# A change to a kernel

A Trainium2 kernel in Tile for eight cores. Each change is traced through the code before it is run; then its result is given, and at the end why.

## The reference

~~~python
import numpy as np
import jax
import jax.numpy as jnp
def _softmax(x, axis=-1):
    return jax.nn.softmax(x, axis=axis)
def _gelu(x):
    return jax.nn.gelu(x, approximate=True)
def _silu(x):
    return jax.nn.silu(x)
def _sigmoid(x):
    return jax.nn.sigmoid(x)
def _layernorm(x, axis=-1, eps=1e-5):
    m = jnp.mean(x, axis=axis, keepdims=True)
    v = jnp.var(x, axis=axis, keepdims=True)
    return (x - m) / jnp.sqrt(v + eps)
def _scatter_add(tgt, idx, src, axis=0):
    return tgt.at[idx].add(src)
def _segment_sum(src, seg, n):
    return jax.ops.segment_sum(src, seg, n)
kernel_name = 'mk_adj_resnorm_d2_adj_64_948a06'
def setup_float32(seed: int = 0):
    np.random.seed(seed)
    _w = jnp.asarray
    def _rec_inputs():
        import jax
        import jax.numpy as jnp
        _gk = jax.random.key(0)
        x = -0.006082 + 1.001 * jax.random.normal(jax.random.fold_in(_gk, 1), (128, 128, 64), jnp.float32)
        _w = (1.0 + jnp.arange(128, dtype=jnp.float32)) ** -0.5
        _w = _w / _w.mean()
        _pij = jnp.clip(0.0625 * _w[:, None] * _w[None, :], 0.0, 1.0)
        _a = jax.random.uniform(jax.random.fold_in(_gk, 2), (128, 128, 128)) < _pij
        _a = jnp.logical_or(_a, jnp.swapaxes(_a, -1, -2))
        _a = jnp.logical_or(_a, jnp.eye(128, dtype=bool))
        _af = _a.astype(jnp.float32)
        _af = _af * jax.random.uniform(jax.random.fold_in(_gk, 3), (128, 128, 128), jnp.float32, 0.05, 4.42607)
        adj = _af
        return x, adj
    x, adj = _rec_inputs()
    def _L0_gnn_setup():
        import jax, jax.numpy as jnp
        import numpy as np
        key = jax.random.key(0)
        ks = jax.random.split(key, 6)
        B, N, F, H, O = (2, 512, 64, 192, 64)
        x = jax.random.normal(ks[0], (B, N, F), dtype=jnp.float32)
        adj = jax.random.normal(ks[1], (B, N, N), dtype=jnp.float32)
        W1 = jax.random.normal(ks[2], (2 * F, H), dtype=jnp.float32) * (1.0 / np.sqrt(2 * F))
        b1 = jax.random.normal(ks[3], (H,), dtype=jnp.float32) * 0.02
        W2 = jax.random.normal(ks[4], (H, O), dtype=jnp.float32) * (1.0 / np.sqrt(H))
        b2 = jax.random.normal(ks[5], (O,), dtype=jnp.float32) * 0.02
        return {'x': x, 'adj': adj, 'W1': W1, 'b1': b1, 'W2': W2, 'b2': b2}
    _L0_gnn_all = _L0_gnn_setup()
    _L0_gnn_in = {k: v for k, v in _L0_gnn_all.items() if k in ('W1', 'b1', 'W2', 'b2', )}
    del _L0_gnn_all
    def _L1_gnn_setup():
        import jax, jax.numpy as jnp
        import numpy as np
        B, N, H = (4, 4096, 64)
        key = jax.random.key(0)
        ks = jax.random.split(key, 12)
        s = 1.0 / np.sqrt(H)
        h = jax.random.normal(ks[0], (B, N, H), dtype=jnp.float32)
        A = jax.random.uniform(ks[1], (B, N, N), dtype=jnp.float32)
        W1 = jax.random.normal(ks[2], (H, H), dtype=jnp.float32) * s
        b1 = jnp.zeros((H,), dtype=jnp.float32)
        W2 = jax.random.normal(ks[3], (H, H), dtype=jnp.float32) * s
        b2 = jnp.zeros((H,), dtype=jnp.float32)
        W_ih = jax.random.normal(ks[4], (3 * H, H), dtype=jnp.float32) * s
        b_ih = jnp.zeros((3 * H,), dtype=jnp.float32)
        W_hh = jax.random.normal(ks[5], (3 * H, H), dtype=jnp.float32) * s
        b_hh = jnp.zeros((3 * H,), dtype=jnp.float32)
        return {'h': h, 'A': A, 'W1': W1, 'b1': b1, 'W2': W2, 'b2': b2, 'W_ih': W_ih, 'b_ih': b_ih, 'W_hh': W_hh, 'b_hh': b_hh}
    _L1_gnn_all = _L1_gnn_setup()
    _L1_gnn_in = {k: v for k, v in _L1_gnn_all.items() if k in ('W1', 'b1', 'W2', 'b2', 'W_ih', 'b_ih', 'W_hh', 'b_hh', )}
    del _L1_gnn_all
    return {
        "x": x,
        "adj": adj,
        "L0_gnn_W1": _L0_gnn_in["W1"],
        "L0_gnn_b1": _L0_gnn_in["b1"],
        "L0_gnn_W2": _L0_gnn_in["W2"],
        "L0_gnn_b2": _L0_gnn_in["b2"],
        "L1_gnn_W1": _L1_gnn_in["W1"],
        "L1_gnn_b1": _L1_gnn_in["b1"],
        "L1_gnn_W2": _L1_gnn_in["W2"],
        "L1_gnn_b2": _L1_gnn_in["b2"],
        "L1_gnn_W_ih": _L1_gnn_in["W_ih"],
        "L1_gnn_b_ih": _L1_gnn_in["b_ih"],
        "L1_gnn_W_hh": _L1_gnn_in["W_hh"],
        "L1_gnn_b_hh": _L1_gnn_in["b_hh"],
    }
def reference_float32(x, adj, L0_gnn_W1, L0_gnn_b1, L0_gnn_W2, L0_gnn_b2, L1_gnn_W1, L1_gnn_b1, L1_gnn_W2, L1_gnn_b2, L1_gnn_W_ih, L1_gnn_b_ih, L1_gnn_W_hh, L1_gnn_b_hh):
    import jax
    import jax.numpy as jnp
    def _L0_gnn_ref(x, adj, W1, b1, W2, b2):
        import jax, jax.numpy as jnp
        import numpy as np
        F = x.shape[-1]
        mask = (adj > 0.0).astype(x.dtype)
        W1a, W1b = (W1[:F], W1[F:])
        xj_proj = x @ W1a
        diff = x[:, :, None, :] - x[:, None, :, :]
        h = jax.nn.relu(xj_proj[:, :, None, :] + diff @ W1b + b1)
        hm = jnp.einsum('bjkh,bjk->bjh', h, mask)
        deg = jnp.sum(mask, axis=-1)
        return hm @ W2 + deg[..., None] * b2
    def _L1_gnn_ref(h, A, W1, b1, W2, b2, W_ih, b_ih, W_hh, b_hh):
        import jax, jax.numpy as jnp
        import numpy as np
        B, N, H = (4, 4096, 64)
        m = jax.nn.relu(jnp.einsum('bnh,hk->bnk', h, W1) + b1)
        m = jax.nn.relu(jnp.einsum('bnh,hk->bnk', m, W2) + b2)
        msg = jax.nn.relu(jnp.einsum('bij,bjh->bih', A, m))
        gi = jnp.einsum('bnh,gh->bng', msg, W_ih) + b_ih
        gh = jnp.einsum('bnh,gh->bng', h, W_hh) + b_hh
        i_r, i_z, i_n = jnp.split(gi, 3, axis=-1)
        h_r, h_z, h_n = jnp.split(gh, 3, axis=-1)
        r = jax.nn.sigmoid(i_r + h_r)
        z = jax.nn.sigmoid(i_z + h_z)
        n = jnp.tanh(i_n + r * h_n)
        return (1.0 - z) * n + z * h
    x = _layernorm(x + _L0_gnn_ref(x, adj, L0_gnn_W1, L0_gnn_b1, L0_gnn_W2, L0_gnn_b2), axis=-1)
    x = _layernorm(x + _L1_gnn_ref(x, adj, L1_gnn_W1, L1_gnn_b1, L1_gnn_W2, L1_gnn_b2, L1_gnn_W_ih, L1_gnn_b_ih, L1_gnn_W_hh, L1_gnn_b_hh), axis=-1)
    return x
_drawn_inputs = setup_float32
def setup_float32(seed=0):
    import zlib
    import numpy as np
    out = dict(_drawn_inputs(seed))
    spreads = {'L1_gnn_b1': (0.0, 0.1),
     'L1_gnn_b2': (0.0, 0.1),
     'L1_gnn_b_ih': (0.0, 0.8),
     'L1_gnn_b_hh': (0.0, 0.8)}
    factors = {'L0_gnn_b1': 3.024}
    for name, (base, spread) in spreads.items():
        noise = np.random.default_rng([zlib.crc32(name.encode()), seed]).standard_normal(out[name].shape)
        drawn = base * np.exp(spread * noise) if base else spread * noise
        out[name] = jnp.asarray(drawn.astype(out[name].dtype))
    for name, factor in factors.items():
        out[name] = (out[name] * factor).astype(out[name].dtype)
    return out
def setup_inputs():
    return {k: jnp.asarray(v).astype(jnp.bfloat16) for k, v in setup_float32(0).items()}
def reference(**inputs):
    out = reference_float32(**{k: v.astype(jnp.float32) for k, v in inputs.items()})
    return jax.tree.map(lambda v: v.astype(jnp.bfloat16), out)
~~~

## The kernel

This version passes the check below.

~~~python
import concourse.bass as bass
from concourse import mybir
from concourse.masks import make_identity
from contextlib import ExitStack
from types import SimpleNamespace
F32 = mybir.dt.float32
BF = mybir.dt.bfloat16
ALU = mybir.AluOpType
ACTF = mybir.ActivationFunctionType
NB = 16
SIZES = (2, 4, 4, 4, 2)
STARTS = (0, 2, 6, 10, 14)
NG = len(SIZES)
GM = max(SIZES)
LSIZES = (4, 4, 4, 3, 1)
LSTARTS = (0, 4, 8, 12, 15)
NL = len(LSIZES)
PG = {STARTS[g] + q: (g, q) for g in range(NG) for q in range(SIZES[g])}
H = 192
S1N = 16
S2N = 8
V2 = 96
LIMIT = V2
MAGIC = 12582912.0
UO = (0, 2, 4, 1, 3, 5)
OFF = 255.0
MAXP = ((0, 0), (0, 1), (1, 0), (1, 1), (2, 0))
ORDER0 = tuple(("p", i, a) for i in range(4) for a in range(2)) + (("o", 0), ("o", 1), ("o", 2))
ORDER = (("p", 0, 0), ("p", 2, 1), ("p", 0, 1), ("o", 0), ("p", 1, 0), ("o", 1), ("p", 1, 1), ("o", 2), ("p", 2, 0), ("p", 3, 0), ("p", 3, 1))
def input_shard_spec():
    s = ("core_a", "core_b", "hbm")
    return {"x": (s, None, None), "adj": (s, None, None)}
def kernel(tc, ins, outs):
    nc = tc.nc
    x, adj, out = ins["x"], ins["adj"], outs[0]
    SUB, MUL, ADD, MAX = ALU.subtract, ALU.mult, ALU.add, ALU.max
    es0 = ExitStack()
    es = ExitStack()
    fin = es0.enter_context(tc.tile_pool(name="fin", bufs=1))
    pool = lambda name, bufs, **kw: es.enter_context(tc.tile_pool(name=name, bufs=bufs, **kw))
    cst = es0.enter_context(tc.tile_pool(name="cst", bufs=1))
    dram = es0.enter_context(tc.tile_pool(name="dram", bufs=1, space=bass.MemoryType.DRAM))
    E = SimpleNamespace()
    E.psD = pool("psD", 4, space=bass.MemoryType.PSUM)
    E.psH = pool("psH", 1, space=bass.MemoryType.PSUM)
    E.psM = pool("psM", 3, space=bass.MemoryType.PSUM)
    E.pq = pool("pq", 9)
    E.pxp = pool("pxp", 8)
    E.rp = pool("rp", 30)
    E.oh = pool("oh", 2)
    E.grp = pool("grp", 2)
    E.grl = pool("grl", 4)
    E.sm = pool("sm", 4)
    es.enter_context(tc.manual_schedule(engines={mybir.EngineType.PE, mybir.EngineType.Activation, mybir.EngineType.DVE, mybir.EngineType.Pool}))
    adjn = cst.tile([128, NB, 128], BF, name="adjn")
    xn = cst.tile([128, NB, 65], BF, name="xn")
    wt = cst.tile([65, 2, H], BF, name="wt")
    g0 = SIZES[0]
    warm = cst.tile([128, 1], F32, name="warm")
    nc.vector.memset(warm[:], 0.0)
    nc.vector.memset(xn[:, :, 64:65], 1.0)
    nc.sync.dma_start(out=adjn[:, 0:g0, :], in_=adj[0:g0].rearrange("b j k -> j b k"))
    nc.sync.dma_start(out=xn[:, 0:g0, 0:64], in_=x[0:g0].rearrange("b n f -> n b f"))
    nc.sync.dma_start(out=wt[0:64], in_=ins["L0_gnn_W1"].rearrange("(t f) h -> f t h", t=2))
    nc.vector.memset(wt[64:65, 1, :], 0.0)
    nc.sync.dma_start(out=wt[64:65, 0, :], in_=ins["L0_gnn_b1"][None, :])
    nc.scalar.activation(out=warm[:], in_=warm[:], func=ACTF.Sigmoid)
    for a, e in ((2, 6), (6, NB)):
        nc.sync.dma_start(out=adjn[:, a:e, :], in_=adj[a:e].rearrange("b j k -> j b k"))
        nc.sync.dma_start(out=xn[:, a:e, 0:64], in_=x[a:e].rearrange("b n f -> n b f"))
    ident = cst.tile([128, 128], BF, name="ident")
    make_identity(nc, ident[:])
    uinc = cst.tile([128, 128], BF, name="uinc")
    nc.gpsimd.memset(uinc[:], 1.0)
    nc.gpsimd.affine_select(out=uinc[:], in_=uinc[:], pattern=[[1, 128]], compare_op=ALU.is_ge, fill=0.0, base=0, channel_multiplier=-1)
    iov = cst.tile([128, V2], F32, name="iov")
    nc.gpsimd.iota(iov[:], pattern=[[1, V2]], base=0, channel_multiplier=0, allow_small_or_imprecise_dtypes=True)
    ustr = cst.tile([128, 128], BF, name="ustr")
    nc.vector.tensor_tensor(out=ustr[:], in0=uinc[:], in1=ident[:], op=SUB)
    uoff = cst.tile([128, 128], BF, name="uoff")
    nc.vector.scalar_tensor_tensor(out=uoff[:], in0=ident[:], scalar=-OFF, in1=uinc[:], op0=MUL, op1=ADD)
    ones = cst.tile([128, 128], BF, name="ones")
    nc.vector.memset(ones[:], 1.0)
    offc = cst.tile([128, 1], F32, name="offc")
    nc.vector.memset(offc[:], OFF)
    w1 = cst.tile([65, 2, H], BF, name="w1")
    nident = cst.tile([128, 128], BF, name="nident")
    nc.gpsimd.tensor_scalar(out=nident[:], in0=ident[:], scalar1=-1.0, scalar2=0.0, op0=MUL, op1=ADD)
    e1 = cst.tile([128, 4, 4, 32], BF, name="e1")
    for p in range(4):
        nc.gpsimd.tensor_copy(out=e1[:, p], in_=nident[:, 32 * p:32 * p + 32][:, None, :].broadcast_to([128, 4, 32]))
    w2 = cst.tile([128, 2, 64], BF, name="w2")
    b2bc = cst.tile([128, 64], BF, name="b2bc")
    g1 = cst.tile([65, 65], BF, name="g1")
    g2 = cst.tile([65, 64], BF, name="g2")
    wih = cst.tile([65, 192], BF, name="wih")
    whh = cst.tile([65, 192], BF, name="whh")
    stks = [cst.tile([65, GM, 128], BF, name=f"stk{i}") for i in range(2)]
    cofr = cst.tile([128, GM, V2], BF, name="cofr")
    b1n = cst.tile([128, 32], BF, name="b1n")
    b1p = cst.tile([128, 32], BF, name="b1p")
    b2s = cst.tile([128, 2, 32], BF, name="b2s")
    hsb = []
    for i in range(3):
        m = cst.tile([128, 2, 256], BF, name=f"hsb{i}")
        nc.gpsimd.memset(m[:, :, H:], 0.0)
        hsb.append(m)
    x1s = []
    for i in range(2):
        t = cst.tile([128, GM, 65], BF, name=f"x1_{i}")
        nc.vector.memset(t[:, :, 64:65], 1.0)
        x1s.append(t)
    b2z = cst.tile([128, 32], BF, name="b2z")
    nc.vector.memset(b2z[:], 0.0)
    stall = cst.tile([128, 3, NB], F32, name="stall")
    live, sparse = [0], [True]
    tasks = []
    def need():
        while live[0] >= 3:
            yield
    def ps(shape, dt, name):
        live[0] += 1
        return E.psM.tile(shape, dt, name=name, tag="m")
    def free():
        live[0] -= 1
    half = cst.tile([128, GM], F32, name="half")
    nc.vector.memset(half[:], -0.5)
    nc.vector.memset(cofr[:], 0.0)
    nc.gpsimd.tensor_scalar(out=cofr[0:1], in0=iov[0:1][:, None, :].broadcast_to([1, GM, V2]), scalar1=float(S2N), scalar2=float(S1N), op0=MUL, op1=ADD)
    def late_constants():
        for t in stks:
            nc.gpsimd.memset(t[64:65], 1.0)
        iv = lambda n: ident[:].rearrange("p (s v) -> p s v", v=n)
        f32_ = cst.tile([128, 2, 32], BF, name="f32_")
        nc.gpsimd.tensor_tensor(out=f32_[:], in0=iv(32)[:, 0:2], in1=iv(32)[:, 2:4], op=ADD)
        nc.gpsimd.tensor_tensor(out=b1p[:], in0=f32_[:, 0], in1=f32_[:, 1], op=ADD)
        nc.gpsimd.tensor_scalar(out=b1n[:], in0=b1p[:], scalar1=-1.0, scalar2=0.0, op0=MUL, op1=ADD)
        nc.gpsimd.memset(b2s[:], 0.0)
        for c in range(2):
            nc.gpsimd.tensor_tensor(out=b2s[:, c, 16 * c:16 * c + 16], in0=b1p[:, 0:16], in1=b1p[:, 16:32], op=ADD)
        nc.gpsimd.memset(w2[:], 0.0)
        nc.gpsimd.memset(g1[:], 0.0)
        nc.gpsimd.memset(g1[64:65, 64:65], 1.0)
        nc.sync.dma_start(out=w2[:, 0, :], in_=ins["L0_gnn_W2"][0:128, :])
        nc.sync.dma_start(out=w2[0:64, 1, :], in_=ins["L0_gnn_W2"][128:192, :])
        nc.sync.dma_start(out=b2bc[:], in_=ins["L0_gnn_b2"][None, :].broadcast_to([128, 64]))
        nc.sync.dma_start(out=g1[0:64, 0:64], in_=ins["L1_gnn_W1"][:, :])
        nc.sync.dma_start(out=g1[64:65, 0:64], in_=ins["L1_gnn_b1"][None, :])
        nc.sync.dma_start(out=g2[0:64], in_=ins["L1_gnn_W2"][:, :])
        nc.sync.dma_start(out=g2[64:65], in_=ins["L1_gnn_b2"][None, :])
        nc.sync.dma_start(out=wih[64:65, 0:64], in_=ins["L1_gnn_b_ih"][None, 128:192])
        nc.sync.dma_start(out=wih[64:65, 64:192], in_=ins["L1_gnn_b_ih"][None, 0:128])
        nc.sync.dma_start(out=whh[64:65, :], in_=ins["L1_gnn_b_hh"][None, :])
        wstk = cst.tile([96, 2, 128], BF, name="wstk")
        nc.sync.dma_start(out=wstk[:, :, 0:64], in_=ins["L1_gnn_W_ih"].rearrange("(t p) h -> p t h", t=2))
        nc.sync.dma_start(out=wstk[:, :, 64:128], in_=ins["L1_gnn_W_hh"].rearrange("(t p) h -> p t h", t=2))
        for _ in range(24):
            yield
        yield from need()
        pw = ps([128, 2, 96], BF, "pw")
        for t in range(2):
            nc.tensor.transpose(pw[:, t, :], wstk[:, t, :], ident[0:96, 0:96])
        yield
        yield
        pwf = pw[:].rearrange("p t g -> p (t g)")
        nc.scalar.copy(wih[0:64, 64:192], pwf[0:64, 0:128])
        nc.scalar.copy(wih[0:64, 0:64], pwf[0:64, 128:192])
        nc.scalar.copy(whh[0:64, :], pwf[64:128, :])
        free()
        yield
    scr = [dram.tile([32, 4, H], BF, name=f"scr{b}") for b in range(NB)]
    outacc = fin.tile([128, NB, 64], BF, name="outacc")
    every = fin.tile([128, 8, NB, 64], BF, name="every")
    S, RPN, AE, PX, HT, R = {}, {}, {}, {}, {}, {}
    AT, MT, S1, S2, AVT, NINV, MD = {}, {}, {}, {}, {}, {}, {}
    s1n, s2n = [0] * NG, [0] * NG
    flat = lambda t: t.rearrange("p a k -> p (a k)")
    def prep_p(g):
        G, b0 = SIZES[g], STARTS[g]
        yield from need()
        pt = ps([65, GM, 128], BF, "pt")
        for q in range(G):
            nc.tensor.transpose(pt[:, q, :], xn[:, b0 + q, :], ident[:])
        yield
        xt = E.grp.tile([65, GM, 128], BF, name="xtr")
        nc.scalar.copy(xt[:, 0:G], pt[:, 0:G])
        free()
        yield
        if g == 0:
            nc.vector.scalar_tensor_tensor(out=w1[:, 0, :], in0=wt[:, 0, :], scalar=-1.0, in1=wt[:, 1, :], op0=MUL, op1=SUB)
            nc.vector.tensor_scalar(out=w1[:, 1, :], in0=wt[:, 1, :], scalar1=-1.0, scalar2=None, op0=MUL)
        else:
            yield
        for q in range(G):
            b = b0 + q
            yield from need()
            pp = ps([128, 2, H], F32, "pp")
            nc.tensor.matmul(flat(pp[:]), xt[:, q, :], flat(w1[:]), start=True, stop=True)
            yield
            s = E.pq.tile([128, 2, H], BF, name="s")
            nc.scalar.copy(s[:], pp[:])
            free()
            S[b] = s
            if g > 0:
                nc.sync.dma_start(out=scr[b][:].rearrange("v p h -> p v h"), in_=s[:, 0, :])
                px = E.pxp.tile([128, 4, H], BF, name="px")
                nc.sync.dma_start(out=px[:], in_=scr[b][:].rearrange("v p h -> v (p h)")[None].broadcast_to([4, 32, 4 * H]))
                PX[b] = px
            yield
    def rpn(g):
        for q in range(SIZES[g]):
            b = STARTS[g] + q
            rp = E.pq.tile([128, H], BF, name="rp")
            nc.gpsimd.tensor_scalar(out=rp[:], in0=S[b][:, 0, :], scalar1=0.0, scalar2=NINV[g][:, q:q + 1], op0=ALU.min, op1=MUL)
            RPN[b] = rp
            yield
    def make_s1(g, r1):
        G = SIZES[g]
        s1 = E.oh.tile([128, GM * 4, S1N, 32], BF, name="s1")
        S1[g] = s1
        r1v = r1[:, 0:G].rearrange("p q (a v) -> p (q a) v", v=32)
        for s in range(S1N):
            nc.vector.tensor_scalar(out=s1[:, 0:G * 4, s, :], in0=r1v, scalar1=float(s + 1), scalar2=None, op0=ALU.is_equal)
            s1n[g] = s + 1
            if s % 2 == 1 or g > 1:
                yield
        if g > 0:
            md = E.grl.tile([128, GM, 128], BF, name="md")
            for a in range(2):
                thr = 4.0 * sum(m[1] == a for m in MAXP)
                nc.vector.tensor_scalar(out=md[:, 0:G, 64 * a:64 * a + 64], in0=r1[:, 0:G, 64 * a:64 * a + 64], scalar1=thr, scalar2=None, op0=ALU.is_le)
            MD[g] = md
        yield
    def make_s2(g, r2):
        G = SIZES[g]
        s2 = E.oh.tile([128, GM * 6, S2N, 16], BF, name="s2")
        S2[g] = s2
        r2v = r2[:, 0:G].rearrange("p q (t v) -> p (q t) v", v=16)
        pl = g >= 2
        for s in range(S2N):
            s2n[g] = s + 1
            (nc.gpsimd if pl else nc.vector).tensor_scalar(out=s2[:, 0:G * 6, s, :], in0=r2v, scalar1=float(s + 1), scalar2=None, op0=ALU.is_equal)
            if pl:
                yield
                yield
                if s % 2:
                    yield
            elif s % 2 == 1:
                yield
    def prep_a(g):
        G, b0 = SIZES[g], STARTS[g]
        yield from need()
        pa = ps([128, GM, 128], BF, "pa")
        for q in range(G):
            nc.tensor.transpose(pa[:, q, :], adjn[:, b0 + q, :], ident[:])
        yield
        at = E.grl.tile([128, GM, 128], BF, name="at")
        mt = E.grl.tile([128, GM, 128], BF, name="mt")
        if g == 0:
            nc.vector.tensor_scalar(out=mt[:, 0:G], in0=pa[:, 0:G], scalar1=0.0, scalar2=None, op0=ALU.is_gt)
        nc.scalar.copy(at[:, 0:G], pa[:, 0:G])
        free()
        yield
        if g > 0:
            nc.vector.tensor_scalar(out=mt[:, 0:G], in0=at[:, 0:G], scalar1=0.0, scalar2=None, op0=ALU.is_gt)
            yield
        yield from need()
        pr = ps([128, GM, 128], F32, "pr")
        nc.tensor.matmul(flat(pr[:, 0:G]), uoff[:], flat(mt[:, 0:G]), start=True, stop=True)
        yield from need()
        dg = ps([128, GM], F32, "dg")
        for q in range(G):
            nc.tensor.matmul(dg[:, q:q + 1], mt[:, q, :], ones[:, 0:1], start=True, stop=True)
        yield
        r1 = E.grp.tile([128, GM, 128], BF, name="r1")
        nc.scalar.activation(out=r1[:, 0:G], in_=pr[:, 0:G], func=ACTF.Identity, bias=offc[:])
        free()
        d16 = E.sm.tile([128, GM], F32, name="d16")
        nc.vector.tensor_scalar(out=d16[:, 0:G], in0=dg[:, 0:G], scalar1=float(S1N), scalar2=None, op0=SUB)
        free()
        yield
        c1 = E.sm.tile([128, GM], F32, name="c1")
        nc.vector.tensor_scalar(out=c1[:, 0:G], in0=d16[:, 0:G], scalar1=0.0, scalar2=(S2N - 1) / 2.0, op0=MAX, op1=ADD)
        if g > 0:
            yield
        nc.vector.tensor_scalar(out=c1[:, 0:G], in0=c1[:, 0:G], scalar1=1.0 / S2N, scalar2=MAGIC, op0=MUL, op1=ADD)
        if g > 0:
            yield
        cb = E.sm.tile([128, GM], BF, name="cb")
        nc.vector.tensor_scalar(out=cb[:, 0:G], in0=c1[:, 0:G], scalar1=MAGIC, scalar2=None, op0=SUB)
        if g > 0:
            yield
            yield
        yield from need()
        se = ps([128, 3, GM], F32, "se")
        nc.tensor.matmul(se[:, 0, 0:G], ustr[:], cb[:, 0:G], start=True, stop=True)
        nc.tensor.matmul(se[:, 1, 0:G], uinc[:], cb[:, 0:G], start=True, stop=True)
        nc.tensor.matmul(se[:, 2, 0:G], ones[:], cb[:, 0:G], start=True, stop=True)
        if g <= 1:
            tasks.append((g, make_s1(g, r1)))
        yield
        if g > 0:
            yield
        st = stall[:, :, b0:b0 + G]
        nc.scalar.copy(st, se[:, :, 0:G])
        free()
        ni = E.sm.tile([128, GM], F32, name="ni")
        nc.vector.scalar_tensor_tensor(out=ni[:, 0:G], in0=cb[:, 0:G], scalar=float(S2N), in1=d16[:, 0:G], op0=MUL, op1=SUB)
        NINV[g] = ni
        yield from need()
        pn = ps([128, GM, 128], BF, "pn")
        for q in range(G):
            nc.tensor.transpose(pn[:, q, :], r1[:, q, :], ident[:])
        yield
        a0 = E.grp.tile([128, GM, V2], BF, name="a0")
        a1 = E.grp.tile([128, GM, V2], BF, name="a1")
        ib = iov[:, None, :].broadcast_to([128, G, V2])
        nc.vector.tensor_tensor(out=a0[:, 0:G], in0=ib, in1=st[:, 0, :, None].broadcast_to([128, G, V2]), op=ALU.is_ge)
        r1n = E.grp.tile([128, GM, 128], BF, name="r1n")
        nc.scalar.copy(r1n[:, 0:G], pn[:, 0:G])
        free()
        yield
        nc.vector.tensor_tensor(out=a1[:, 0:G], in0=ib, in1=st[:, 1, :, None].broadcast_to([128, G, V2]), op=ALU.is_ge)
        st8 = E.sm.tile([128, GM], BF, name="st8")
        nc.vector.tensor_scalar(out=st8[:, 0:G], in0=st[:, 0, :], scalar1=float(S2N), scalar2=None, op0=MUL)
        yield
        am = E.grl.tile([128, GM, V2], BF, name="am")
        nc.vector.tensor_tensor(out=am[:, 0:G], in0=a1[:, 0:G], in1=a0[:, 0:G], op=SUB)
        tasks.append((g, make_ae(g, am)))
        if g > 1:
            tasks.append((g, make_s1(g, r1)))
        yield
        if g > 0:
            yield
            yield
            yield
        yield from need()
        r2p = ps([128, GM, V2], F32, "r2p")
        nc.tensor.matmul(flat(r2p[:, 0:G]), ones[:], flat(cofr[:, 0:G]), start=True, stop=False, skip_group_check=True)
        for q in range(G):
            nc.tensor.matmul(r2p[:, q, :], r1n[:, q, :], am[:, q, :], start=False, stop=False, skip_group_check=True)
            nc.tensor.matmul(r2p[:, q, :], st8[:, q:q + 1].broadcast_to([128, 128]), am[:, q, :], start=False, stop=True, skip_group_check=True)
        yield
        r2 = E.grp.tile([128, GM, V2], BF, name="r2")
        nc.scalar.mul(r2[:, 0:G], r2p[:, 0:G], -1.0)
        free()
        yield
        tasks.append((g, make_s2(g, r2)))
        yield from need()
        pat = ps([V2, GM, 128], BF, "pat")
        for q in range(G):
            nc.tensor.transpose(pat[:, q, :], am[:, q, :], ident[:])
        yield
        avt = E.grl.tile([V2, GM, 128], BF, name="avt")
        nc.scalar.mul(avt[:, 0:G], pat[:, 0:G], -1.0)
        free()
        AT[g], MT[g], AVT[g] = at, mt, avt
        yield
        while any(STARTS[g] + q not in S for q in range(G)):
            yield
        tasks.append((g, rpn(g)))
    def make_ae(g, am):
        for q in range(SIZES[g]):
            ae = E.pq.tile([128, 6, S2N, 16], BF, name="ae")
            nc.gpsimd.tensor_copy(out=ae[:], in_=am[:, q, :].rearrange("p (u v) -> p u v", v=16)[:, :, None, :].broadcast_to([128, 6, S2N, 16]))
            AE[STARTS[g] + q] = ae
            yield
            yield
    def pair(b, g, q, o):
        kind, *o = o
        d = E.psD.tile([128, 512], F32, name="d")
        use_max = g > 0 and kind == "p" and tuple(o) in MAXP
        for i in range(2):
            dd = d[:, H * i:H * i + H]
            if kind == "p":
                p = 2 * o[1] + i
                lt = S1[g][:, 4 * q + p, 4 * o[0]:4 * o[0] + 4].rearrange("p s v -> p (s v)")
                if not use_max:
                    nc.tensor.matmul(dd, e1[:, p].rearrange("p s v -> p (s v)"), S[b][:, 0, :], start=True, stop=False)
                nc.tensor.matmul(dd, lt, S[b][:, 1, :], start=use_max, stop=True)
            else:
                u = UO[2 * o[0] + i]
                nc.tensor.matmul(dd, AE[b][:, u].rearrange("p s v -> p (s v)"), S[b][:, 0, :], start=True, stop=False)
                nc.tensor.matmul(dd, S2[g][:, 6 * q + u].rearrange("p s v -> p (s v)"), S[b][:, 1, :], start=False, stop=True)
        def evac():
            r = E.rp.tile([128, 2, H], BF, name="r")
            rf = r[:].rearrange("p a h -> p (a h)")
            if use_max:
                nc.vector.tensor_tensor(out=rf, in0=d[:, 0:2 * H], in1=PX[b][:, 2 * o[1]:2 * o[1] + 2].rearrange("p a h -> p (a h)"), op=ALU.min)
            elif kind == "p" and o[0] in (1, 3) and o[1] == 0:
                nc.vector.tensor_scalar(out=rf, in0=d[:, 0:2 * H], scalar1=0.0, scalar2=None, op0=MAX)
            else:
                nc.scalar.activation(out=rf, in_=d[:, 0:2 * H], func=ACTF.Relu)
            R[b][(kind, *o)] = r
        return evac
    def finish(b, g, q):
        hm = E.psH.tile([128, 2, H], F32, name="hm")
        mm = lambda p, k, lt, rhs, st, sp: nc.tensor.matmul(hm[32 * p:32 * p + 32, k, :], lt, rhs, start=st, stop=sp, skip_group_check=True)
        for c in range(2):
            for k, u in enumerate(UO):
                p, cu = divmod(u, 2)
                if cu == c:
                    mm(p, 1, b2s[:, c, :], R[b][("o", k // 2)][:, k % 2, :], c == 0, c == 1)
            if c == 0:
                mm(3, 1, b2z[:], R[b][("o", 0)][:, 0, :], True, True)
        for c in range(4):
            for p in range(4):
                w = b1n if g > 0 and (c, p // 2) in MAXP else b1p
                mm(p, 0, w[:], R[b][("p", c, p // 2)][:, p % 2, :], c == 0, False)
        for p in range(4):
            mm(p, 0, ident[:, 32 * p:32 * p + 32], RPN[b][:], False, g == 0)
        if g > 0:
            for p in range(4):
                mm(p, 0, MD[g][:, q, 32 * p:32 * p + 32], S[b][:, 1, :], False, True)
        yield
        hs = hsb[b % 3]
        nc.scalar.copy(hs[:, :, 0:H], hm[:])
        yield
        yield
        yield from need()
        ht = ps([128, 2, 128], F32, "ht")
        for hh in range(2):
            nc.tensor.matmul(ht[:, hh, :], hs[:, 0, 128 * hh:128 * hh + 128], ident[:], start=True, stop=False)
            nc.tensor.matmul(ht[:, hh, :], hs[0:V2, 1, 128 * hh:128 * hh + 128], AVT[g][:, q, :], start=False, stop=True)
        yield
        h = E.pq.tile([128, 2, 128], BF, name="h")
        nc.scalar.copy(h[:], ht[:])
        free()
        HT[b] = h
        if b + 1 in LSTARTS or b == NB - 1:
            tasks.insert(0, (99, l1([l for l in range(NL) if LSTARTS[l] <= b][-1])))
        yield
    def layernorm(o, xi, G):
        mvt = E.sm.tile([128, GM, 2], F32, name="mvt")
        sts = []
        for q in range(G):
            st = E.sm.tile([128, 6], F32, name="bst")
            nc.vector.bn_stats(out=st[:], in_=xi[:, q, :])
            sts.append(st)
            if q == 1 and G > 2:
                for i in range(2):
                    nc.vector.bn_aggr(out=mvt[:, i, :], in_=sts[i][:])
                yield
        for i in range(2 if G > 2 else 0, G):
            nc.vector.bn_aggr(out=mvt[:, i, :], in_=sts[i][:])
        yield
        yield
        rs = E.sm.tile([128, GM], F32, name="rs")
        ve = E.sm.tile([128, GM], F32, name="ve")
        nc.vector.tensor_scalar(out=ve[:, 0:G], in0=mvt[:, 0:G, 1], scalar1=1e-5, scalar2=None, op0=ADD)
        nc.gpsimd.tensor_tensor(out=rs[:, 0:G], in0=ve[:, 0:G], in1=half[:, 0:G], op=ALU.pow)
        xc = E.grp.tile([128, GM, 64], F32, name="xc")
        nc.vector.tensor_tensor(out=xc[:, 0:G], in0=xi[:, 0:G], in1=mvt[:, 0:G, 0:1].broadcast_to([128, G, 64]), op=SUB)
        yield
        yield
        yield
        yield
        yield
        nc.vector.tensor_tensor(out=o, in0=xc[:, 0:G], in1=rs[:, 0:G, None].broadcast_to([128, G, 64]), op=MUL)
        yield
    fsrc = cst.tile([128, 8], F32, name="fsrc")
    fall = cst.tile([128, 8, 8], F32, name="fall")
    fint = cst.tile([128, 2], mybir.dt.int32, name="fint")
    ecc = es.enter_context(ExitStack())
    cc = ecc.enter_context(tc.collective(replica_groups=[list(range(8))], shared_outs=[every[:], fall[0:1]], sems=NL + 1))
    def flag_send():
        fm = E.sm.tile([128, 1], F32, name="fm")
        nc.vector.reduce_max(out=fm[0:1], in_=stall[0:1, 2, :], axis=mybir.AxisListType.X)
        yield
        nc.vector.tensor_scalar(out=fsrc[0:1], in0=fm[0:1].broadcast_to([1, 8]), scalar1=float(LIMIT), scalar2=None, op0=ALU.is_gt)
        yield
        cc.remote_dma_broadcast_einops(fall[0:1], fsrc[0:1], remote_sem=cc.sems[NL], repeat="R p f -> S p R f")
        yield
    def flag_receive():
        cc.wait_inc(cc.sems[NL], 16, acquire=[fall[0:1]])
        yield
        fr = E.sm.tile([128, 1], F32, name="fr")
        nc.vector.reduce_max(out=fr[0:1], in_=fall[0:1].rearrange("p a b -> p (a b)"), axis=mybir.AxisListType.X)
        yield
        nc.vector.tensor_copy(out=fint[0:1, 0:1], in_=fr[0:1])
        yield
    def send(g):
        sl = slice(LSTARTS[g], LSTARTS[g] + LSIZES[g])
        cc.remote_dma_broadcast_einops(every[:, :, sl, :].rearrange("p r b f -> p r (b f)"), outacc[:, sl, :].rearrange("p b f -> p (b f)"), remote_sem=cc.sems[g], repeat="R p f -> S p R f")
    def receive(g):
        sl = slice(LSTARTS[g], LSTARTS[g] + LSIZES[g])
        cc.wait_inc(cc.sems[g], 16, acquire=[every[:, :, sl, :]])
        for b in range(LSTARTS[g], LSTARTS[g] + LSIZES[g]):
            nc.sync.dma_start(out=out.rearrange("(r b) p f -> p r b f", r=8)[:, :, b, :], in_=every[:, :, b, :])
    def l1(g):
        G, b0 = LSIZES[g], LSTARTS[g]
        yield from need()
        zp = ps([128, GM, 64], F32, "zp")
        for q in range(G):
            b = b0 + q
            nc.tensor.matmul(zp[:, q, :], HT[b][:, 0, :], w2[:, 0, :], start=True, stop=False)
            nc.tensor.matmul(zp[:, q, :], HT[b][:, 1, :], w2[:, 1, :], start=False, stop=False)
            nc.tensor.matmul(zp[:, q, :], MT[PG[b][0]][:, PG[b][1], :], b2bc[:], start=False, stop=True)
        yield
        xr = E.grp.tile([128, GM, 64], F32, name="xr")
        nc.vector.tensor_tensor(out=xr[:, 0:G], in0=zp[:, 0:G], in1=xn[:, b0:b0 + G, 0:64], op=ADD)
        free()
        yield
        x1 = x1s[g % 2]
        yield from layernorm(x1[:, 0:G, 0:64], xr, G)
        yield
        yield
        yield from need()
        xt = ps([65, GM, 128], BF, "xt")
        for q in range(G):
            nc.tensor.transpose(xt[:, q, :], x1[:, q, :], ident[:])
        yield
        x1t = E.grp.tile([65, GM, 128], BF, name="x1t")
        nc.scalar.copy(x1t[:, 0:G], xt[:, 0:G])
        stk = stks[g % 2]
        free()
        yield
        yield
        yield from need()
        m1p = ps([65, GM * 128], F32, "m1p")
        nc.tensor.matmul(m1p[:, 0:G * 128], g1[:], flat(x1t[:, 0:G]), start=True, stop=True)
        yield
        m1 = E.grp.tile([65, GM, 128], BF, name="m1")
        nc.scalar.activation(out=flat(m1[:, 0:G]), in_=m1p[:, 0:G * 128], func=ACTF.Relu)
        free()
        yield
        yield
        yield from need()
        m2p = ps([128, GM, 64], F32, "m2p")
        for q in range(G):
            nc.tensor.matmul(m2p[:, q, :], m1[:, q, :], g2[:], start=True, stop=True)
        yield
        m2 = E.grp.tile([128, GM, 64], BF, name="m2")
        nc.scalar.activation(out=m2[:, 0:G], in_=m2p[:, 0:G], func=ACTF.Relu)
        free()
        yield
        yield
        yield from need()
        msp = ps([64, GM, 128], F32, "msp")
        for q in range(G):
            nc.tensor.matmul(msp[:, q, :], m2[:, q, :], AT[PG[b0 + q][0]][:, PG[b0 + q][1], :], start=True, stop=True)
        yield
        nc.scalar.activation(out=stk[0:64, 0:G], in_=msp[:, 0:G], func=ACTF.Relu)
        free()
        yield
        yield
        rz = E.grp.tile([128, GM, 128], BF, name="rz")
        nn = E.grp.tile([128, GM, 64], BF, name="nn")
        c1 = E.grp.tile([128, GM, 64], BF, name="gc1")
        c2 = E.grp.tile([128, GM, 64], BF, name="gc2")
        def gate(hh):
            n = min(2, G - 2 * hh)
            yield from need()
            gp = ps([128, 2, 256], F32, "gp")
            for u in range(n):
                nc.tensor.matmul(gp[:, u, 64:256], x1t[:, 2 * hh + u, :], whh[:], start=u == 0, stop=False, skip_group_check=True)
            for u in range(n):
                nc.tensor.matmul(gp[:, u, 0:192], stk[:, 2 * hh + u, :], wih[:], start=False, stop=True, skip_group_check=True)
            sl = slice(2 * hh, 2 * hh + n)
            yield
            nc.scalar.activation(out=rz[:, sl, :], in_=gp[:, 0:n, 64:192], func=ACTF.Sigmoid)
            yield
            t1 = E.grp.tile([128, 2, 64], F32, name="t1")
            nc.vector.tensor_tensor(out=t1[:, 0:n], in0=gp[:, 0:n, 192:256], in1=rz[:, sl, 0:64], op=MUL)
            yield
            nc.vector.tensor_tensor(out=t1[:, 0:n], in0=gp[:, 0:n, 0:64], in1=t1[:, 0:n], op=ADD)
            free()
            yield
            nc.scalar.activation(out=nn[:, sl, :], in_=t1[:, 0:n], func=ACTF.Tanh)
            yield
        gates = [gate(hh) for hh in range((G + 1) // 2)]
        k = 0
        while gates:
            gates = [x_ for x_ in gates if next(x_, 1) is None]
            k += 1
            if k == 4:
                nc.vector.tensor_scalar(out=c2[:, 0:G], in0=rz[:, 0:G, 64:128], scalar1=-1.0, scalar2=1.0, op0=MUL, op1=ADD)
                nc.vector.scalar_tensor_tensor(out=c1[:, 0:G], in0=rz[:, 0:G, 64:128], scalar=1.0, in1=x1[:, 0:G, 0:64], op0=ADD, op1=MUL)
            if gates:
                yield
        t4 = E.grp.tile([128, GM, 64], F32, name="t4")
        nc.vector.tensor_tensor(out=c2[:, 0:G], in0=nn[:, 0:G], in1=c2[:, 0:G], op=MUL)
        yield
        nc.vector.tensor_tensor(out=t4[:, 0:G], in0=c2[:, 0:G], in1=c1[:, 0:G], op=ADD)
        yield
        yield from layernorm(outacc[:, b0:b0 + G, :], t4, G)
        if sparse[0]:
            send(g)
        yield
    def dense():
        with ExitStack() as ds:
            dp = lambda name, bufs, **kw: ds.enter_context(tc.tile_pool(name="dn_" + name, bufs=bufs, **kw))
            E.psH = dp("psH", 2, space=bass.MemoryType.PSUM)
            E.psM = dp("psM", 3, space=bass.MemoryType.PSUM)
            one, two, E.pq, E.grp, E.sm = dp("one", 1), dp("two", 2), dp("pq", 5), dp("grp", 2), dp("sm", 4)
            z = one.tile([128, 128, 32], BF, name="z")
            nc.vector.memset(z[:], 0.0)
            dscr = [dram.tile([128, H], BF, name=f"dscr{b}") for b in range(NB)]
            for g in range(NG):
                G, b0 = SIZES[g], STARTS[g]
                pa = E.psM.tile([128, GM, 128], BF, name="pa", tag="m")
                for q in range(G):
                    nc.tensor.transpose(pa[:, q, :], adjn[:, b0 + q, :], ident[:])
                AT[g] = E.grp.tile([128, GM, 128], BF, name="at")
                nc.scalar.copy(AT[g][:, 0:G], pa[:, 0:G])
                MT[g] = E.grp.tile([128, GM, 128], BF, name="mt")
                nc.vector.tensor_scalar(out=MT[g][:, 0:G], in0=AT[g][:, 0:G], scalar1=0.0, scalar2=None, op0=ALU.is_gt)
                pt = E.psM.tile([65, GM, 128], BF, name="pt", tag="m")
                for q in range(G):
                    nc.tensor.transpose(pt[:, q, :], xn[:, b0 + q, :], ident[:])
                xt = E.grp.tile([65, GM, 128], BF, name="xtr")
                nc.scalar.copy(xt[:, 0:G], pt[:, 0:G])
                for q in range(G):
                    b = b0 + q
                    mt = MT[g][:, q, :]
                    pp = E.psM.tile([128, 2, H], F32, name="pp", tag="m")
                    nc.tensor.matmul(flat(pp[:]), xt[:, q, :], flat(w1[:]), start=True, stop=True)
                    sq = two.tile([128, 2, H], BF, name="sq")
                    nc.scalar.copy(sq[:], pp[:])
                    nc.sync.dma_start(out=dscr[b][:], in_=sq[:, 0, :])
                    for a in range(4):
                        zo = z[:, 32 * a:32 * a + 32, :].rearrange("p j c -> p (j c)")[:, 0:1024:33]
                        nc.vector.tensor_scalar(out=zo, in0=mt[:, 32 * a:32 * a + 32], scalar1=-1.0, scalar2=None, op0=MUL)
                    hm = E.psH.tile([128, H], F32, name="hm")
                    for a in range(4):
                        nc.tensor.matmul(hm[32 * a:32 * a + 32, :], mt[:, 32 * a:32 * a + 32], sq[:, 1, :], start=True, stop=False, skip_group_check=True)
                    for a in range(4):
                        pb = two.tile([128, 32, H], BF, name="pb")
                        nc.sync.dma_start(out=pb[:], in_=dscr[b][32 * a:32 * a + 32, :][None].broadcast_to([128, 32, H]))
                        nc.vector.tensor_tensor(out=pb[:], in0=pb[:], in1=sq[:, 1:2, :].broadcast_to([128, 32, H]), op=ALU.min)
                        for i in range(32):
                            nc.tensor.matmul(hm[32 * a:32 * a + 32, :], z[:, 32 * a + i, :], pb[:, i, :], start=False, stop=i == 31, skip_group_check=True)
                    hs = two.tile([128, 256], BF, name="hs")
                    nc.vector.memset(hs[:, H:], 0.0)
                    nc.scalar.copy(hs[:, 0:H], hm[:])
                    ht = E.psM.tile([128, 2, 128], F32, name="ht", tag="m")
                    for hh in range(2):
                        nc.tensor.matmul(ht[:, hh, :], hs[:, 128 * hh:128 * hh + 128], ident[:], start=True, stop=True)
                    HT[b] = E.pq.tile([128, 2, 128], BF, name="h")
                    nc.scalar.copy(HT[b][:], ht[:])
                    if b + 1 in LSTARTS or b == NB - 1:
                        for _ in l1([l for l in range(NL) if LSTARTS[l] <= b][-1]):
                            pass
            with tc.collective(replica_groups=[list(range(8))], shared_outs=[every[:]], sems=1) as dc:
                dc.remote_dma_broadcast_einops(every[:].rearrange("p r b f -> p r (b f)"), outacc[:].rearrange("p b f -> p (b f)"), remote_sem=dc.sems[0], repeat="R p f -> S p R f")
                dc.wait_inc(dc.sems[0], 16, acquire=[every[:]])
            for b in range(NB):
                nc.sync.dma_start(out=out.rearrange("(r b) p f -> p r b f", r=8)[:, :, b, :], in_=every[:, :, b, :])
    def step(upto=99):
        for t in list(tasks):
            if t[0] <= upto and t in tasks and next(t[1], 1) is not None:
                tasks.remove(t)
    def run(key):
        while any(t[0] <= key for t in tasks):
            step(key)
    tasks += [(0, prep_a(0)), (0, prep_p(0))]
    pending = None
    evs = []
    for g in range(NG):
        if g == 0:
            while s1n[0] < 4:
                step()
            tasks.append((1, late_constants()))
        if g == NG - 1:
            tasks.append((99, flag_send()))
        if g + 1 < NG:
            tasks += [(g + 1, prep_a(g + 1)), (g + 1, prep_p(g + 1))]
        for q in range(SIZES[g]):
            b = STARTS[g] + q
            R[b] = {}
            for j, o in enumerate(ORDER0 if g == 0 else ORDER):
                if g == 0:
                    while (s1n[0] < 4 * o[1] + 4 or b not in S) if o[0] == "p" else (s2n[0] < S2N or b not in AE):
                        step(0)
                ev = pair(b, g, q, o)
                if b == NB - 1 and j == 8:
                    tasks.append((99, flag_receive()))
                if j == 3 and pending is not None:
                    tasks.insert(0, (98, finish(*pending)))
                step()
                if g == 0:
                    step(1)
                ev()
            pending = (b, g, q)
        run(g + 1)
    tasks.insert(0, (98, finish(*pending)))
    run(99)
    flag = nc.values_load(fint[0:1, 0:1], min_val=0, max_val=1)
    for g in range(NL):
        receive(g)
    es.close()
    with tc.If(flag > 0):
        sparse[0] = False
        dense()
    es0.close()
~~~

## The check

Each version is built for the chip and then run in the instruction-level simulator with its race detector on. The run must end, and the outputs must be finite and agree with the reference within bounds. A version can fail by a data race, a semaphore race, a deadlock, NaN or inf, wrong values, a read of memory that it has not written, or a refusal by the build. The simulator fills memory that was never written with NaN and refuses most reads of bytes that still belong to an earlier tile. Tile gives a tile its slot at its first write; tiles of one tag take their slots in the order in which the code first writes them, while other ready work may be reordered; a deadlock over slots is found when the kernel is built.

## Change 1, to the kernel above

~~~diff
--- before.py
+++ after.py
@@ -12,8 +12,8 @@
 STARTS = (0, 2, 6, 10, 14)
 NG = len(SIZES)
 GM = max(SIZES)
-LSIZES = (4, 4, 4, 3, 1)
-LSTARTS = (0, 4, 8, 12, 15)
+LSIZES = (2, 4, 4, 3, 2, 1)
+LSTARTS = (0, 2, 6, 10, 13, 15)
 NL = len(LSIZES)
 PG = {STARTS[g] + q: (g, q) for g in range(NG) for q in range(SIZES[g])}
 H = 192
@@ -211,7 +211,7 @@
         for q in range(SIZES[g]):
             b = STARTS[g] + q
             rp = E.pq.tile([128, H], BF, name="rp")
-            nc.gpsimd.tensor_scalar(out=rp[:], in0=S[b][:, 0, :], scalar1=0.0, scalar2=NINV[g][:, q:q + 1], op0=ALU.min, op1=MUL)
+            nc.scalar.activation(out=rp[:], in_=S[b][:, 0, :], func=ACTF.Relu, scale=NINV[g][:, q:q + 1])
             RPN[b] = rp
             yield
     def make_s1(g, r1):
@@ -296,7 +296,7 @@
         nc.tensor.matmul(se[:, 0, 0:G], ustr[:], cb[:, 0:G], start=True, stop=True)
         nc.tensor.matmul(se[:, 1, 0:G], uinc[:], cb[:, 0:G], start=True, stop=True)
         nc.tensor.matmul(se[:, 2, 0:G], ones[:], cb[:, 0:G], start=True, stop=True)
-        if g <= 1:
+        if g == 0:
             tasks.append((g, make_s1(g, r1)))
         yield
         if g > 0:
@@ -327,7 +327,7 @@
         am = E.grl.tile([128, GM, V2], BF, name="am")
         nc.vector.tensor_tensor(out=am[:, 0:G], in0=a1[:, 0:G], in1=a0[:, 0:G], op=SUB)
         tasks.append((g, make_ae(g, am)))
-        if g > 1:
+        if g > 0:
             tasks.append((g, make_s1(g, r1)))
         yield
         if g > 0:
~~~

### Trace

1. Hunks in order.
   - `LSIZES`/`LSTARTS`: five L1 groups become six. This touches `NL`, the collective's `sems=NL + 1`, the slices of `outacc` and `every`, the parities of `x1s` and `stks`, and the interleaving of `l1` with tags of `grp`, `sm` and `pq`.
   - `rpn`: the `rp` tile (tag `rp`, [128, 192] BF) is now written by a scalar activation instead of a Pool op. It reads `S[b][:, 0, :]` and `NINV[g][:, q:q + 1]`.
   - `if g == 0` and `if g > 0`: `make_s1` of group 1 is queued later, after `make_ae`. This touches tags `s1`, `md` and `r1`.

2. Do the L1 groups still cover each batch? They are 0-1, 2-5, 6-9, 10-12, 13-14 and 15: 16 batches, no overlap. `finish` starts an `l1` when `b + 1 in LSTARTS or b == NB - 1`, so after b = 1, 5, 9, 12, 14 and 15. The selectors give l = 0, 1, 2, 3, 4, 5. Each `HT[b]` exists by then, since finishes are queued in batch order.

3. Semaphores: `NL` is 6, so seven are requested. `send(g)` uses `cc.sems[0..5]`, the flag uses `cc.sems[6]`, and `range(NL)` receives six with 16 each. Sender and receiver use the same slices. No index is shared, so this part closes.

4. Slots of the `grl` tags, four each: can `at` of group 4 wait for ever on `at` of group 0? The readers of `AT[0]` are now in `l1(0)`, queued after batch 1's finish, during group 1. `prep_a(4)` is queued at the start of group 3. The first slot is read far earlier in program order than the fifth write.

5. Do closer `l1` runs exhaust four `bst` slots? The starts after batches 12 and 14 are about 22 pair steps apart, 11 per batch. The first layernorm comes in about the first ten steps of an `l1`, and the second only after the gates, roughly 40 steps in. For the last two groups the sizes are 2 and 1, so at most three tiles are live. Size 2 aggregates only after both statistics, but even two such runs hold four. The exact `need()` delays are not worked out here; no cycle is visible at these offsets.

6. `x1s[g % 2]` and `stks[g % 2]`: groups 3 and 5 share parity 1. Group 5 starts after batch 15, over 30 steps after group 3. Group 3's gates and its `c1` read of `x1` come near step 30 to 35 of its own run, while group 5 writes `x1` about ten steps into its own. The readers precede the overwrite on this estimate.

7. `make_s1` of group 1: is `S1[1]` set before `pair` reads it? `run(g + 1)` after group 0 drains every task of key at most 1, including the newly queued one. `r1` has two slots and `prep_a(2)` is queued only after that drain, so the reads of `r1` of group 1 come before the write of the next `r1` in program order. `MD[1]` is also written before `finish` reads it.

8. Legality of the new activation: input is BF in SBUF, output BF in SBUF, and scale is a [128, 1] F32 operand. The Trainium skill's ScalarE activation page allows per-partition scale pointers and gives `func(scale * in + bias)`. `NINV[g]` is written in `prep_a` before `rpn` is queued, and `rpn` waits for `S`.

9. Does it compute the same number? `w1[:, 0]` is `-wt0 - wt1`, so S0 = -P, where P is the self projection with the bias. A pair gives relu(-S0 + S1) = relu(P + S1). An empty one-hot slot leaves relu(P). The correction must be -n·relu(P), where n is the number of empty second-level slots, `cb*8 - d16`. The old code gives min(S0, 0)·n = -n·relu(P), as needed.

10. New value: relu(n·S0). Is n negative? `c1` rounds max(d16, 0)/8 upward, so 8·cb is at least d16 and n ≥ 0. Then relu(n·S0) = n·max(S0, 0). With n = 5 and S0 = -2, the old value is -10 and the new one 0. With S0 = 2, the old is 0 and the new 10. The difference is n·|S0| everywhere.

11. Does a later sign absorb it? `finish` adds it with `ident[:, 32 * p:32 * p + 32], RPN[b][:]`, positive identity, unchanged. A row of degree 10 has d16 = -6, cb = 0, n = 6, so the error is 6·|S0| per hidden unit, against a sum of ten relus. It goes through `w2` and the residual layernorm to the output. All terms stay finite.

12. The regrouping and the moved `make_s1` close on the printed lines; the slot timing of `l1` is the remaining build risk. The certain fault is the lost negative sign and half in `rpn`. The forecast is a build that runs to the end with finite, wrong outputs.

Verdict before the run: it gives wrong values (chance of passing: 2 in 100).

### Result

The version gave wrong values.

~~~text
AssertionError: relative error 2.945588e-01 > 2e-2
assert 0.2945587848766091 < 0.02
~~~

## Trying a fix

Steps 9 to 11 found this fault: relative error 0.2945587848766091 against 0.02 is the sign and half lost in `rpn`. Relu cannot return a negative correction, so this repair hands it the negated `NINV` and subtracts its result in `finish`; this keeps the scalar activation.

~~~diff
--- before.py
+++ after.py
@@ -306,5 +306,5 @@
         free()
         ni = E.sm.tile([128, GM], F32, name="ni")
-        nc.vector.scalar_tensor_tensor(out=ni[:, 0:G], in0=cb[:, 0:G], scalar=float(S2N), in1=d16[:, 0:G], op0=MUL, op1=SUB)
+        nc.vector.scalar_tensor_tensor(out=ni[:, 0:G], in0=cb[:, 0:G], scalar=-float(S2N), in1=d16[:, 0:G], op0=MUL, op1=ADD)
         NINV[g] = ni
         yield from need()
@@ -409,5 +409,5 @@
                 mm(p, 0, w[:], R[b][("p", c, p // 2)][:, p % 2, :], c == 0, False)
         for p in range(4):
-            mm(p, 0, ident[:, 32 * p:32 * p + 32], RPN[b][:], False, g == 0)
+            mm(p, 0, nident[:, 32 * p:32 * p + 32], RPN[b][:], False, g == 0)
         if g > 0:
             for p in range(4):
~~~

`NINV` becomes -n, so `rp` is relu(-n·S0) = n·relu(P), and `nident` adds -n·relu(P), the old value. Only `rpn` reads `NINV`; `nident` already exists, so no tile or instruction is added. The failing version reached the value comparison, so slots were no obstacle. What remains is a second wrong value hidden by the first, such as an early overwrite of `x1s` or `stks`, which the step counts make unlikely. Chance of passing: 93 in 100.

The patched version passed the check.

The run confirms that the two hunks together bring the outputs within the bound; neither was run alone, and the patched version was not run on a chip. The patch cures the fault. It adds no order and gives up no part of the change: the correction stays on the scalar engine, and the regrouping and the moved `make_s1` stay. The only reader of `NINV` is `rpn`, so no other place needs mending.

## Why change 1 failed

The Trainium skill's ScalarE page gives func(scale · in + bias), so Relu comes after the scale, its result is never negative, and the sign of the scale picks the half of the input that survives. Before the change `ALU.min` kept the negative half and a count of at least 0 preserved its sign, which suited the positive `ident`. A chip would compute the same wrong sum, because the formula and operands fix it.

The trace in hindsight. The forecast of the trace was right; steps 10 and 11 decided it, with the sign of S0 from step 9.

Step 9 is false in two places. "empty second-level slots" should be empty slots of both levels: step 11's own row of degree 10 has cb = 0, and its 6 empty slots are all first-level. "A pair gives relu(-S0 + S1)" does not hold for `use_max` pairs, which take min(S1, S0), with `b1n` and `MD` completing the sum. An empty slot still contributes relu(P) there, so the conclusion stands.

Steps 5 and 6 rest on estimated step counts. The patched version keeps the regrouping and the moved `make_s1` and passes, so the doubts of steps 4 to 7 did not turn into a failure in this check.

To carry over. When a min-and-multiply on one engine is replaced by a Relu activation with a scale, write out the result for both signs of the input, then follow its sign into the matrix that adds it.
